# A change to a kernel

A Trainium2 kernel in raw Bass. Each change is traced through the code before it is run; then its result is given, and at the end why.

## The inputs

From the reference program:

~~~python
kernel_name = 'mk_macaron_d4_jaxref_r8_1ab274'
~~~

The reference program's inputs, by name, type and shape:

~~~text
L0_attn_x: float32 [1, 2048, 128]
L0_attn_w_qkv: float32 [128, 384]
L0_attn_w_out: float32 [128, 128]
L0_attn_pos_bias: float32 [44, 16]
L0_attn_scale_embed: float32 [44, 8]
L0_attn_if_gain: float32 [16]
L0_ffn_w_gate: float32 [352, 128]
L0_ffn_w_up: float32 [352, 128]
L0_ffn_w_down: float32 [128, 352]
L1_attn_wq: float32 [128, 128]
L1_attn_bq: float32 [128]
L1_attn_wk: float32 [128, 128]
L1_attn_bk: float32 [128]
L1_attn_wv: float32 [128, 128]
L1_attn_bv: float32 [128]
L1_attn_wo: float32 [128, 128]
L1_attn_bo: float32 [128]
L1_ffn_wqkv: float32 [2, 128, 1536]
L1_ffn_q_scale: float32 [2, 64]
L1_ffn_k_scale: float32 [2, 64]
L1_ffn_wo: float32 [2, 512, 128]
L1_ffn_ln_g: float32 [2, 128]
L1_ffn_ln_b: float32 [2, 128]
L1_ffn_w1: float32 [2, 128, 682]
L1_ffn_b1: float32 [2, 682]
L1_ffn_w2: float32 [2, 341, 128]
L1_ffn_b2: float32 [2, 128]
L2_attn_Wq: float32 [128, 128]
L2_attn_bq: float32 [128]
L2_attn_Wk: float32 [128, 128]
L2_attn_bk: float32 [128]
L2_attn_Wv: float32 [128, 128]
L2_attn_bv: float32 [128]
L2_attn_Wo: float32 [128, 128]
L2_attn_bo: float32 [128]
L2_ffn_w_router: float32 [8, 128]
L2_ffn_w1: float32 [128, 2048]
L2_ffn_w2: float32 [2048, 128]
L3_attn_Wq: float32 [128, 128]
L3_attn_bq: float32 [128]
L3_attn_Wk: float32 [128, 128]
L3_attn_bk: float32 [128]
L3_attn_Wv: float32 [128, 128]
L3_attn_bv: float32 [128]
L3_attn_Wp: float32 [128, 128]
L3_attn_bp: float32 [128]
L3_attn_rel_bias_table: float32 [32, 16]
L3_ffn_Wr: float32 [128, 8]
L3_ffn_br: float32 [8]
L3_ffn_W1: float32 [8, 128, 512]
L3_ffn_b1: float32 [8, 512]
L3_ffn_W2: float32 [8, 512, 128]
L3_ffn_b2: float32 [8, 128]
~~~

## The kernel

This version passes the check below. Parts that the changes do not touch are left out, as marked.

~~~python
from contextlib import ExitStack
import numpy as np
import concourse.bass as bass
from concourse import mybir
ALU = mybir.AluOpType
ACT = mybir.ActivationFunctionType
AXX = mybir.AxisListType.X
F32 = mybir.dt.float32
BF16 = mybir.dt.bfloat16
I32 = mybir.dt.int32
N = 2048
NT = 16
# ... lines 13 to 18 left out
ONES = float(np.frombuffer(np.array([0x3F803F80], np.uint32).tobytes(), np.float32)[0])
def const_arrays():
    f = np.float32
    c = {}
    ident = np.eye(128, dtype=f)
# ... lines 24 to 66 left out
    neg = np.zeros((16, 2, 384), f)
# ... lines 68 to 77 left out
class Queue:
    def __init__(self, sem):
        self.sem, self.count, self.items, self.waited = sem, 0, [], {}
    def wait(self, *tokens):
        for t in tokens:
            if not t:
                continue
            if isinstance(t, list):
                self.wait(*t)
            elif self.waited.get(t[0].num, 0) < t[1]:
                self.waited[t[0].num] = t[1]
                self.items.append(lambda e, t=t: e.wait_ge(t[0], t[1]))
    def do(self, fn, *tokens):
        self.wait(*tokens)
        self.count += 1
        self.items.append(lambda e: fn(e).then_inc(self.sem, 1))
        return (self.sem, self.count)
    def now(self):
        return (self.sem, self.count) if self.count else None
    def tt(self, o, a, b, op, *w):
        return self.do(lambda e: e.tensor_tensor(o, a, b, op), *w)
    def ts(self, o, a, s1, s2, op0, op1, *w):
# ... lines 100 to 104 left out
    def red(self, o, a, op, *w, neg=None, mag=None):
        return self.do(lambda e: e.tensor_reduce(o, a, AXX, op, negate=neg, apply_absolute_value=mag), *w)
    def copy(self, o, a, *w):
        return self.do(lambda e: e.tensor_copy(o, a), *w)
    def act(self, o, a, f, *w, bias=0.0, scale=1.0, acc=None):
        return self.do(lambda e: e.activation(o, a, f, bias=bias, scale=scale, accum_out=acc), *w)
    def fill(self, o, v, *w):
        return self.do(lambda e: e.memset(o, v), *w)
    def recip(self, o, a, *w):
        return self.do(lambda e: e.reciprocal(o, a), *w)
    def mm(self, parts, *w):
        def fn(e):
            for o, l, r, a, z in parts:
                last = e.matmul(o, l, r, start=a, stop=z, skip_group_check=True)
            return last
        return self.do(fn, *w)
    def tr(self, parts, ident, *w):
        def fn(e):
            for o, a in parts:
                k = a.shape[0]
                last = e.transpose(o, a, ident[0:k, 0:k])
            return last
        return self.do(fn, *w)
class DmaSem:
    def __init__(self, sem):
        self.sem, self.count = sem, 0
    def load(self, q, o, a, *w):
        q.wait(*w)
        self.count += 16
        q.items.append(lambda e: e.dma_start(o, a).then_inc(self.sem, 16))
        return (self.sem, self.count)
class Arena:
    def __init__(self, t, size):
        self.t, self.size, self.at = t, size, 0
# ... lines 139 to 157 left out
def bc(a, shape, *at):
    for x in at:
        a = a.unsqueeze(x)
    return a.broadcast_to(list(shape))
class Prog:
    pass
def build(nc, I, out, scr):
    ctx = ExitStack()
    with ctx:
        def sb(name, n):
            return ctx.enter_context(nc.sbuf_tensor(name, [128, n], F32))
        def sem(name):
            return ctx.enter_context(nc.semaphore(name))
        g = Prog()
        g.I, g.scr = I, scr
        g.X = shaped(sb("X", 2048)[:, :], (NT, 128))
        g.XN = shaped(sb("XN", 2048)[:, :], (NT, 128))
        g.XT = sb("XT", 2052)
        g.C = sb("C", 128 * 4 + 16 + 128)
        g.identb = ctx.enter_context(nc.sbuf_tensor("identb", [128, 128], BF16))
        g.st = shaped(sb("st", 96)[:, :], (NT, 6))
        g.mv = shaped(sb("mv", 32)[:, :], (NT, 2))
# ... lines 180 to 182 left out
        g.ar = Arena(sb("AR", 41500), 41500)
        ps = ctx.enter_context(nc.psum_tensor("ps", [128, 4096], F32))
        g.ps = ps
        g.bank = [ps[:, 512 * b:512 * b + 512] for b in range(8)]
        g.free = [None] * 8
        g.early = {}
        V, A, G, P, S = (Queue(sem(n)) for n in ("s_dve", "s_act", "s_pool", "s_pe", "s_sp"))
        g.V, g.A, g.G, g.P, g.S = V, A, G, P, S
# ... lines 191 to 193 left out
        g.d_st = [DmaSem(sem("d_st%d" % i)) for i in range(2)]
        g.d_ms = [DmaSem(sem("d_ms%d" % i)) for i in range(4)]
# ... lines 196 to 199 left out
        g.ident, g.anti, g.shift, g.carry = (g.C[:, 128 * i:128 * i + 128] for i in range(4))
# ... lines 201 to 205 left out
        stages = [l0_ffn, l0_attn, l0_ffn, l1_ffn, l1_attn, l1_ffn,
# ... lines 207 to 212 left out
        S.wait(t, *[(d.sem, d.count) for d in [g.d_scr] + g.d_ps])
        block = ctx.enter_context(nc.Block())
        @block.vector
        def _(e):
# ... lines 217 to 219 left out
        def _(e):
# ... lines 221 to 223 left out
        def _(e):
# ... lines 225 to 227 left out
        def _(e):
# ... lines 229 to 231 left out
        def _(e):
# ... lines 233 to 235 left out
def barrier(g):
    tokens = [q.now() for q in (g.V, g.A, g.G, g.P)]
    for q in (g.V, g.A, g.G, g.P, g.S):
        q.wait(*tokens)
    g.free = [None] * 8
def statistics(g, src, c, *w):
    V, G = g.V, g.G
    ts = [V.do(lambda e, k=k: e.bn_stats(g.st[:, 4 * c + k, :], src[k]), *w) for k in range(4)]
# ... lines 244 to 266 left out
def turn(g, src, dst, ready, scale=None, bias=None, shifted=False, banks=(0, 1)):
    A, V, P = g.A, g.V, g.P
# ... lines 269 to 286 left out
def quant(g, dst, src, ng, m, *w):
    V, G = g.V, g.G
# ... lines 289 to 293 left out
    ts = V.ts(s, s, 1.0 / 6.0, 1e-12, ALU.mult, ALU.max, t)
# ... lines 295 to 303 left out
def l0_ffn(g):
    V, A, G, P, S = g.V, g.A, g.G, g.P, g.S
# ... lines 306 to 308 left out
        g.wr.at = 0
# ... lines 310 to 337 left out
    for c in range(4):
        x4 = g.XN[:, 4 * c:4 * c + 4, :].rearrange("p a (b k) -> p (a b) k", k=16)
        mm = [z[:, 0:32] for z in m[0]]
# ... lines 341 to 362 left out
    def down(c):
# ... lines 364 to 370 left out
        te = [g.free[6], g.free[7]]
        parts = []
# ... lines 373 to 379 left out
    def add(c):
        t = ty[c]
        xs = g.X[:, 4 * c:4 * c + 4, :].rearrange("p a b -> p (a b)")
# ... lines 383 to 391 left out
def l0_attn(g):
    V, A, G, P, S = g.V, g.A, g.G, g.P, g.S
    ar = g.ar
    I = g.I
# ... lines 396 to 438 left out
        for k, dst, o in ((0, QT, 0), (1, KT, PAD), (2, VT, PAD)):
# ... lines 440 to 445 left out
    g.free[2] = g.free[3] = [g.free[2], g.free[3]]
# ... lines 447 to 450 left out
    def score_steps(c):
# ... lines 452 to 459 left out
        def gather(j, first, last):
            gr, b = j // 8, j // 8 % 2
# ... lines 462 to 470 left out
        for gr in range(6):
# ... lines 472 to 480 left out
    def soft_steps(c):
        flat = "p a b -> p (a b)"
# ... lines 483 to 528 left out
    def value_steps(c):
        pair = {}
# ... lines 531 to 547 left out
        def close():
# ... lines 549 to 554 left out
            xs = g.X[:, 4 * c:4 * c + 4, :].rearrange("p a b -> p (a b)")
# ... lines 556 to 569 left out
def weave(*lists):
    order = sorted((a + (b - a) * (i + 0.5) / len(x), k, i) for k, (x, a, b) in enumerate(lists) for i in range(len(x)))
    for _, k, i in order:
        lists[k][0][i]()
def l1_ffn(g):
    V, A, G, P, S = g.V, g.A, g.G, g.P, g.S
    ar = g.ar
    I = g.I
# ... lines 578 to 583 left out
    XF = g.XN
    tx = tn
    for l in range(2):
        ar.at = mark
        g.wr.at = 0
# ... lines 589 to 606 left out
        rq = ar.f32(NT, 256)
        trot = [g.d_ms[c].load(S, rq[:, 4 * c:4 * c + 4, :],
# ... lines 609 to 612 left out
        SQ = ar.f32(1024)
# ... lines 614 to 619 left out
        PB = ar.f32(3, 8, 192)
        PT = ar.f32(8, 128)
        PTP = ar.f32(8, 128, parts=64)
        OT = ar.f32(2, 4, 128)
# ... lines 624 to 627 left out
        tz = [V.fill(g.XT[64:128, 0:1], 0.0), G.fill(KTA[:, :, 0:64], 0.0), G.fill(VP[:, 7, :], 0.0)]
        tT = turn(g, XF, g.XT, tx, shifted=True)
# ... lines 630 to 636 left out
        last = {"t2": None, "sq": None, "s": None}
        qkr, tkt, tqt, trn, te, tp, tv, tpt, tot, tnb, tpr, trq, txo = ({} for _ in range(13))
        h2free, gsfree, htfree = [None] * 2, [None] * 2, [None] * 2
        th2, txt, tht, tb2, txc, txn = ({} for _ in range(6))
        def scale_rotation(i):
            r4 = rq[:, i, :].rearrange("p (a b) -> p a b", a=4)
            trq[i] = G.tt(r4, r4, QS, ALU.mult, trot[i // 4], tw)
        def proj(i, j):
            b = bank()
            t = P.mm([(g.bank[b], g.XT[:, 128 * i:128 * i + 128], WQ[:, 512 * j:512 * j + 512], True, True)],
                     g.free[b], tT[i // 4], tT[max(0, i * 128 - 1) // 512], tz, tw)
            if j < 2:
                sq = A.act(SQ[:, 512 * j:512 * j + 512], g.bank[b], ACT.Square, t, last["sq"])
                tpr[i, j] = b, t, sq
            else:
                tv1 = A.act(VS[:, i % 7, :], g.bank[b], ACT.Copy, t, vfree[i % 7])
                tv2 = V.copy(VP[:, i % 8, :], g.bank[b][64:128, :], tv1, vpfree[i % 8], tz)
# ... lines 654 to 660 left out
        def rotate(i):
# ... lines 662 to 664 left out
            for j in range(2):
                b, t, sq = tpr[i, j]
                src = g.bank[b].rearrange("p (h d) -> p h d", h=8)
                o1 = QK[:, q2, 512 * j:512 * j + 512].rearrange("p (h d) -> p h d", h=8)
                o2 = T2[:, 512 * j:512 * j + 512].rearrange("p (h d) -> p h d", h=8)
                V.tt(o1, src, bc(r4[:, 2 * j, :], [128, 8, 64], 1), ALU.mult, t, sq, trq[i], qkfree[q2])
                V.tt(o2[:, :, 0:32], src[:, :, 32:64], bc(r4[:, 2 * j + 1, 0:32], [128, 8, 32], 1), ALU.mult, last["t2"])
                t = V.tt(o2[:, :, 32:64], src[:, :, 0:32], bc(r4[:, 2 * j + 1, 32:64], [128, 8, 32], 1), ALU.mult)
                g.free[b] = [t, sq]
                ta.append(t)
            tr = V.red(rn[:, r, :], SQ.rearrange("p (a b) -> p a b", b=64), ALU.add, tpr[i, 0][2], tpr[i, 1][2],
                       rnfree[r])
            last["sq"] = tr
            t1 = G.tt(QK[:, q2, :], QK[:, q2, :], T2, ALU.add, ta)
            last["t2"] = t1
            t = G.tt(rn[:, r, :], rn[:, r, :], g.half[:, :], ALU.pow, tr)
            t = G.ts(rn[:, r, :], rn[:, r, :], 1e12, None, ALU.min, None, t)
            ko = QK[:, q2, 512:1024].rearrange("p (h d) -> p h d", h=8)
            t2 = G.tt(ko, ko, bc(rn[:, r, 8:16], [128, 8, 64], 2), ALU.mult, t, t1)
            trn[i] = G.ts(rn[:, r, 0:8], rn[:, r, 0:8], 8.0, None, ALU.mult, None, t)
            qkr[i] = [t1, t2]
        def turn_q(i):
            b = bank()
            t = P.tr([(g.bank[b][:, 128 * k:128 * k + 128], QK[:, i % 3, 128 * k:128 * k + 128]) for k in range(4)],
                     g.ident, g.free[b], qkr[i])
            qkfree[i % 3] = t
            g.free[b] = tqt[i] = A.act(QT[:, i % 2, :, :].rearrange("p a b -> p (a b)"), g.bank[b], ACT.Copy, t,
                                       qtfree[i % 2])
        def turn_k(i):
            b = bank()
            t = P.tr([(g.bank[b][:, 128 * k:128 * k + 128], QK[:, i % 3, 512 + 128 * k:640 + 128 * k]) for k in range(4)],
                     g.ident, g.free[b], qkr[i])
            qkfree[i % 3] = t
            g.free[b] = tkt[i] = A.act(KTA[:, :, 64 + 128 * i:192 + 128 * i],
                                       g.bank[b].rearrange("p (a b) -> p a b", a=4), ACT.Copy, t)
        def place():
            return {h: g.bank[2 * (h % 2) + h // 4][:, 192 * (h // 2 % 2):192 * (h // 2 % 2) + 192] for h in range(8)}
        def scores(i):
            where = place()
            bnd = bc(band[:, 1 if i == 0 else 0, :], [128, 2, 192], 1)
            parts = [(g.bank[b][:, 0:384].rearrange("p (s k) -> p s k", s=2), g.identb[:, :], bnd, True, False)
                     for b in range(4)]
            for h in range(8):
                p = 64 * (h % 2)
                parts.append((where[h], QT[p:p + 64, i % 2, h // 2, :],
                              KTA[p:p + 64, h // 2, 128 * i:128 * i + 192], False, True))
            t = P.mm(parts, tqt[i], tkt[i], tkt.get(i - 1), last["s"], tband)
            qtfree[i % 2] = t
            v = g.ps[:, 0:2048].rearrange("p (a b) -> p a b", a=4)[:, :, 0:384].rearrange("p a (s k) -> p a s k", s=2)
            nv = nb[:, i % 2, :].rearrange("p (a s o) -> p o a s", a=2, s=2)
            for o in range(2):
                t = V.red(nv[:, o], v[:, 2 * o:2 * o + 2], ALU.max, t, nbfree[i % 2], neg=True)
            t = V.tt(nb[:, i % 2, :], nb[:, i % 2, :], rn[:, i % 4, 0:8], ALU.mult, t, trn[i])
            tnb[i] = t
        def exps(i, heads):
            where = place()
            for h in heads:
                te[i] = A.act(PB[:, i % 3, h, :], where[h], ACT.Exp,
                              tnb[i], pbfree[i % 3], scale=rn[:, i % 4, h:h + 1], bias=nb[:, i % 2, h:h + 1],
                              acc=rs[:, i % 3, h:h + 1])
            last["s"] = nbfree[i % 2] = rnfree[i % 4] = te[i]
        def exps0(i):
            exps(i, (0, 1, 2))
        def exps1(i):
            exps(i, (3, 4, 5))
        def exps2(i):
            exps(i, (6, 7))
        def divide(i):
            t = V.recip(rs[:, i % 3, :], rs[:, i % 3, :], te[i])
            tp[i] = V.tt(PB[:, i % 3, :, :], PB[:, i % 3, :, :], bc(rs[:, i % 3, :], [128, 8, 192], 2), ALU.mult, t)
        def turn_weights(i, k):
            b = bank()
            t = P.tr([(g.bank[b][:, 128 * h:128 * h + 128], PB[:, i % 3, 4 * k + h, 64:192]) for h in range(4)],
                     g.ident, g.free[b], tp[i])
            g.free[b] = A.act(PT[:, 4 * k:4 * k + 4, :].rearrange("p a b -> p (a b)"), g.bank[b],
                              ACT.Copy, t, ptfree[0])
            tpt.setdefault(i, []).append(g.free[b])
            b = bank()
            t = P.tr([(g.bank[b][0:64, 128 * h:128 * h + 128], PB[:, i % 3, 4 * k + h, 0:64]) for h in range(4)],
                     g.ident, g.free[b])
            g.free[b] = V.copy(PTP[:, 4 * k:4 * k + 4, :].rearrange("p a b -> p (a b)"),
                               g.bank[b][0:64, :], t, ptfree[0])
            tpt[i].append(g.free[b])
# ... lines 748 to 752 left out
        def values(i):
# ... lines 754 to 756 left out
            for n in range(16):
                h = n // 4 * 2 + n % 2
                o = g.bank[b][64 * (h % 2):64 * (h % 2) + 64, 128 * (h // 2):128 * (h // 2) + 128]
                if n % 4 < 2:
                    parts.append((o, VS[:, i % 7, 64 * h:64 * h + 64], PT[:, h, :], True, False))
                else:
                    parts.append((o, VP[:, vp, 64 * h:64 * h + 64], PTP[:, h, :], False, True))
            t = P.mm(parts, g.free[b], tpt[i], tv[i], tv.get(i - 1), tz)
            ptfree[0] = vfree[i % 7] = vpfree[vp] = t
            g.free[b] = tot[i] = A.act(OT[:, i % 2, :, :].rearrange("p a b -> p (a b)"), g.bank[b], ACT.Copy, t,
                                       otfree[i % 2])
        def outward(i):
            b = bank()
            t = P.mm([(g.bank[b][:, 0:128], OT[:, i % 2, k, :], WO[:, k, :], k == 0, k == 3) for k in range(4)],
                     tot[i], g.free[b])
            otfree[i % 2] = t
            g.free[b] = txo[i] = V.tt(XF[:, i, :], g.bank[b][:, 0:128], XF[:, i, :], ALU.add, t, tT)
        def shift(c):
            own = XF[:, 4 * c:4 * c + 4, :]
            to = [txo[i] for i in range(4 * c, 4 * c + 4)]
            txc[c] = G.copy(XC[:, c, :], XF[:, 4 * c + 3, 64:128], to)
            t1 = G.copy(H2[:, c % 2, :, 0:64], own[:, :, 0:64], to, h2free[c % 2])
# ... lines 779 to 782 left out
            if c:
                parts.append((o[:, 0, :], g.carry, XC[:, c - 1, :], False, True))
            tm = P.mm(parts, to, g.free[b], txc.get(c - 1))
            g.free[b] = t = A.act(H2[:, c % 2, :, 64:128], o, ACT.Copy, tm, h2free[c % 2])
            tb2[c] = G.tt(own, own, bc(B2, [128, 4, 128], 1), ALU.add, tm, txc[c], t1, tw)
            four = [H2[:, c % 2, k, :] for k in range(4)]
            th2[c] = center(g, four, four, c, statistics(g, four, c, t, t1))
        def turn_h(c):
            b = bank()
            t = P.tr([(g.bank[b][:, 128 * k:128 * k + 128], H2[:, c % 2, k, :]) for k in range(4)], g.ident, th2[c],
                     g.free[b])
            h2free[c % 2] = t
            g.free[b] = txt[c] = A.act(g.XT[:, 512 * c:512 * c + 512], g.bank[b], ACT.Identity, t, scale=LG[:, 0:1],
                                       bias=LG[:, 1:2])
        def up(c):
            tht[c] = []
            rh = g.XT[:, 512 * c:512 * c + 512]
            for m in range(3):
                r, n = min(128, 341 - 128 * m), (3 * c + m) % 2
                b1, b0 = bank(), bank()
                t1 = P.mm([(g.bank[b1][0:r, :], W1[:, 341 + 128 * m:341 + 128 * m + r], rh, True, True)], txt[c],
                          g.free[b1])
                t0 = P.mm([(g.bank[b0][0:r, :], W1[:, 128 * m:128 * m + r], rh, True, True)], g.free[b0])
# ... lines 806 to 810 left out
                tht[c].append(t)
        def down(c):
# ... lines 813 to 816 left out
            for k in range(4):
                for m in range(3):
                    r = min(128, 341 - 128 * m)
                    parts.append((g.bank[b][:, 128 * k:128 * k + 128], HT[0:r, c % 2, m, 128 * k:128 * k + 128],
                                  W2[0:r, m, :], m == 0, m == 2))
            htfree[c % 2] = t = P.mm(parts, tht[c], g.free[b])
            xs = XF[:, 4 * c:4 * c + 4, :].rearrange("p a b -> p (a b)")
            g.free[b] = t = V.tt(xs, g.bank[b], xs, ALU.add, t, tb2[c])
# ... lines 825 to 829 left out
        order = ((proj_q, 0), (proj_k, 0), (rotate, 0), (scores, 3), (proj_v, 0), (divide, 4), (turn_k, 2),
# ... lines 831 to 833 left out
        for i in range(NT + 10):
            if i + 1 < NT:
                scale_rotation(i + 1)
            for step, lag in order:
                if 0 <= i - lag < NT:
                    step(i - lag)
            for step, lag in ((down, 13), (up, 12), (turn_h, 11), (shift, 10)):
                if i >= lag and (i - lag) % 4 == 0 and i - lag < NT:
                    step((i - lag) // 4)
        barrier(g)
        tx = [None] * 16
def attn8(g, pre, names, scale, causal):
    V, A, G, P, S = g.V, g.A, g.G, g.P, g.S
    ar = g.ar
    I = g.I
    W = ar.f32(6 if causal else 4, 128)
    bqk = ar.f32(4 if causal else 2)
    bvb = ar.f32(2, 128)
    for k in range(len(names)):
        g.d_w.load(S, W[:, k, :], I[pre + names[k]])
    g.d_w.load(S, bqk, I[pre + "bqk"])
    tw = g.d_w.load(S, bvb, I[pre + "bvo"])
    SK = ar.bf16(2, 2, 4, 2048)
    VV = ar.f32(NT, 16, 9)
    AO = g.XN
    MX = ar.f32(2, 4, 4, 4)
    MN = ar.f32(2, 16)
    MR = ar.f32(2, 16)
    MP = ar.bf16(2, 3, 16)
    MT = ar.bf16(2, 512)
    OT = ar.f32(2, 512)
    RD = ar.f32(2, 4, 4)
    thb = None
    if causal:
        HBB = ar.bf16(4, 16, 256)
        antib = ar.bf16(128)
        V.copy(antib, g.anti)
    mark = ar.at
    ring = 3 if causal else 4
    F = ar.f32(ring, 512)
    R = ar.f32(ring, 512)
    CP = ar.bf16(ring, 3, 512)
    if causal:
        F2 = ar.f32(ring, 512)
        HB = ar.f32(16, 256)
        g.wr.at = 0
        ROT = g.wr.f32(2, 2048)
        trot = g.d_r.load(S, ROT, I["c_rot8"])
    tn = normalize(g, g.X, g.XN)
# ... lines 883 to 890 stand in the diff
        g.d_b.load(S, hot, I["c_hot"])
        g.d_b.load(S, neg, I["c_neg"])
        t = g.d_b.load(S, tab, I["L3_attn_rel_bias_table"])
        t0 = P.mm([(g.bank[6][0:16, 0:384], tab, hot[:, 0:384], True, True)], t, g.free[6])
        t1 = P.mm([(g.bank[7][0:16, 0:384], tab, hot[:, 384:768], True, True)], g.free[7])
        t0 = V.tt(neg[:, 0:384], neg[:, 0:384], g.bank[6][0:16, 0:384], ALU.add, t0)
        t1 = V.tt(neg[:, 384:768], neg[:, 384:768], g.bank[7][0:16, 0:384], ALU.add, t1)
        g.free[6], g.free[7] = t0, t1
        t = g.d_scr.load(S, g.scr["bias"], neg, t0, t1)
        S.wait(t)
        tneg = t
        src = g.scr["bias"]
        def load_bias(v, t):
            for h in range(16):
                ap = bass.AP(src.tensor, src.offset + h * 768 + v * 384, [[1, 128], [1, 256]])
                tl = g.d_h.load(S, HB[:, h, :], ap, t)
            return tl
        tl = load_bias(0, None)
    ff = [None] * ring
    tscr = []
    tf = {}
    def project(m):
        c, k = divmod(m, 2)
        b, n = 2 + k, m % ring
        cols = slice(512 * c, 512 * c + 512)
        t = P.mm([(g.bank[b], W[:, k, :], g.XT[:, cols], True, True)], g.free[b], tT[c], tw)
        t = A.act(F[:, n, :], g.bank[b], ACT.Identity, t, ff[n], bias=bqk[:, k:k + 1])
        g.free[b] = t
        if causal:
            t2 = P.mm([(g.bank[b + 2], W[:, 4 + k, :], g.XT[:, cols], True, True)], g.free[b + 2])
            t2 = A.act(F2[:, n, :], g.bank[b + 2], ACT.Identity, t2, ff[n], bias=bqk[:, 2 + k:3 + k])
            g.free[b + 2] = t2
            t = V.tt(F[:, n, :], F[:, n, :], ROT[:, 0, cols], ALU.mult, t, trot)
            t2 = G.tt(F2[:, n, :], F2[:, n, :], ROT[:, 1, cols], ALU.mult, t2, trot, tones[-1])
            t = [t, t2]
        tf[m] = t
    def part(m):
        c, k = divmod(m, 2)
        n = m % ring
        t = tf[m]
        if causal:
            t = V.tt(F[:, n, :], F[:, n, :], F2[:, n, :], ALU.add, t)
        t1 = A.act(CP[:, n, 0, :], F[:, n, :], ACT.Copy, t)
        t = V.tt(R[:, n, :], F[:, n, :], CP[:, n, 0, :], ALU.subtract, t1)
        tf[m] = t
    def part2(m):
        c, k = divmod(m, 2)
        n = m % ring
        t = A.act(CP[:, n, 1, :], R[:, n, :], ACT.Copy, tf[m])
        t = V.tt(CP[:, n, 2, :], R[:, n, :], CP[:, n, 1, :], ALU.subtract, t)
        ff[n] = g.d_ps[n].load(S, g.scr["parts"][k, :, :, 512 * c:512 * c + 512].rearrange("a p t -> p a t"),
                               CP[:, n, :, :], t)
        tscr.append(ff[n])
    def bias_part(n):
        nonlocal thb, tl
        if n == 0:
            thb = A.act(HBB[:, 3, :, :], HB, ACT.Copy, tl)
            tl = load_bias(1, thb)
        elif n == 1:
            tl = A.act(HBB[:, 0, :, :], HB, ACT.Copy, tl)
            tl = V.tt(HB, HB, HBB[:, 0, :, :], ALU.subtract, tl)
        else:
            tl = A.act(HBB[:, 1, :, :], HB, ACT.Copy, tl)
            thb = V.tt(HBB[:, 2, :, :], HB, HBB[:, 1, :, :], ALU.subtract, tl)
    for m in range(10):
        if causal and m in (3, 7, 9):
            bias_part({3: 0, 7: 1, 9: 2}[m])
        if m >= 2:
            part2(m - 2)
        if m < 8:
            project(m)
        if 1 <= m < 9:
            part(m - 1)
    tall = tscr[-ring:]
    tov = G.fill(VV[:, :, :, 8:9], 1.0, G.now())
    tvv = []
    def project_v(i):
        b = 4 + i % 2
        t = P.mm([(g.bank[b][:, 0:128], g.XT[:, 128 * i:128 * i + 128], W[:, 2, :], True, True)], g.free[b], tT[i // 4])
        g.free[b] = V.tt(VV[:, i, :, 0:8], g.bank[b][:, 0:128].rearrange("p (h d) -> p h d", h=16),
# ... lines 971 to 1146 stand in the diff
    for c in range(4):
        b = 2 + c % 2
        t = P.mm([(g.bank[b][:, 128 * k:128 * k + 128], g.XT[:, 512 * c + 128 * k:512 * c + 128 * k + 128], W[:, 3, :],
                   True, True) for k in range(4)], tT[c], g.free[b])
        xs = g.X[:, 4 * c:4 * c + 4, :].rearrange("p a b -> p (a b)")
        g.free[b] = V.tt(xs, g.bank[b], xs, ALU.add, t, tb)
        settled(g, c, g.free[b])
def l1_attn(g):
    attn8(g, "L1a_", ("wq", "wk", "wv", "wo"), 0.25, False)
def l3_attn(g):
    attn8(g, "L3a_", ("wq", "wk", "wv", "wo", "wqr", "wkr"), 8.0 ** -0.5, True)
def l2_attn(g):
    V, A, G, P, S = g.V, g.A, g.G, g.P, g.S
    ar = g.ar
    I = g.I
    W = ar.f32(4, 128)
    bq = ar.f32(2)
    bb = ar.f32(3, 128)
    sc = ar.f32(NT, 2)
    for k, n in enumerate(("wq", "wk", "wv", "wo")):
        g.d_w.load(S, W[:, k, :], I["L2a_" + n])
    g.d_w.load(S, bq, I["L2a_bq"])
    g.d_w.load(S, bb, I["L2a_bb"])
    tw = g.d_w.load(S, sc, I["c_sc"])
    QT = ar.f32(2048)
    KV = ar.f32(2, 256)
    VO = ar.f32(NT, 130)
    KS = ar.f32(NT, 2, 128)
    R4 = ar.f32(2, 144)
    T1 = ar.f32(2, 144)
    T3 = ar.f32(2, 144)
    tn = normalize(g, g.X, g.XN)
    tT = turn(g, g.XN, g.XT, tn)
    to = G.fill(VO[:, :, 128:130], 1.0)
    tq = []
    for c in range(4):
        b = 2 + c % 2
        t = P.mm([(g.bank[b], W[:, 0, :], g.XT[:, 512 * c:512 * c + 512], True, True)], tT[c], g.free[b], tw)
        g.free[b] = A.act(QT[:, 512 * c:512 * c + 512], g.bank[b], ACT.Relu, t, bias=bq[:, 0:1])
        tq.append(g.free[b])
    kvf = [None, None]
    tk = []
    for i in range(NT):
        b = 4 + i % 2
        t = P.mm([(g.bank[b][:, 0:256], g.XT[:, 128 * i:128 * i + 128],
                   W[:, 1:3, :].rearrange("p a b -> p (a b)"), True, True)], g.free[b], tT[i // 4])
        t1 = V.tt(KV[:, i % 2, 0:128], g.bank[b][:, 0:128], bb[:, 0, :], ALU.add, t, kvf[i % 2])
        t2 = V.tt(VO[:, i, 0:128], g.bank[b][:, 128:256], bb[:, 1, :], ALU.add)
        g.free[b] = t2
        for k in range(2):
            t = V.ts(KS[:, i, k, :], KV[:, i % 2, 0:128], 0.0, sc[:, i, k:k + 1], ALU.max, ALU.mult, t1)
        kvf[i % 2] = t
        tk += [t, t2]
    for k in range(2):
        t = P.mm([(g.bank[6 + k][:, 0:129], KS[:, i, k, :], VO[:, i, 0:129], i == 0, i == NT - 1) for i in range(NT)],
                 g.free[6 + k], tk, to)
        V.tt(R4[:, k, 0:128], g.bank[6 + k][:, 0:128], g.blk8, ALU.mult, t)
        g.free[6 + k] = tr4 = V.ts(R4[:, k, 128:144], g.blk, g.bank[6 + k][:, 128:129], None, ALU.mult, None)
    tf = [None, None]
    tao = []
    for i in range(NT):
        b = 2 + i % 2
        q = i % 2
        t = P.mm([(g.bank[b][:, 0:288], QT[:, 128 * i:128 * i + 128], R4.rearrange("p a b -> p (a b)"), True, True)],
                 g.free[b], tq, tr4)
        t = V.ts(T1[:, q, :], g.bank[b][:, 0:144], sc[:, i, 0:1], None, ALU.mult, None, t, tf[q])
        t = V.stt(T3[:, q, :], g.bank[b][:, 144:288], sc[:, i, 1:2], T1[:, q, :], ALU.mult, ALU.add, t)
        g.free[b] = t
        t = V.ts(T3[:, q, 128:144], T3[:, q, 128:144], 1e-4, None, ALU.max, None, t)
        t = V.recip(T3[:, q, 128:144], T3[:, q, 128:144], t)
        t = V.tt(g.XN[:, i, :].rearrange("p (h d) -> p h d", h=16), T3[:, q, 0:128].rearrange("p (h d) -> p h d", h=16),
                 bc(T3[:, q, 128:144], [128, 16, 8], 2), ALU.mult, t, tT)
        tf[q] = t
        tao.append(t)
    tb = G.tt(g.X, g.X, bc(bb[:, 2, :], [128, NT, 128], 1), ALU.add, tn, tw)
    g.P.wait(tk)
    tT = turn(g, g.XN, g.XT, tao)
    for c in range(4):
        b = 4 + c % 2
        t = P.mm([(g.bank[b][:, 128 * k:128 * k + 128], g.XT[:, 512 * c + 128 * k:512 * c + 128 * k + 128], W[:, 3, :],
                   True, True) for k in range(4)], tT[c], g.free[b])
        xs = g.X[:, 4 * c:4 * c + 4, :].rearrange("p a b -> p (a b)")
        g.free[b] = V.tt(xs, g.bank[b], xs, ALU.add, t, tb)
        settled(g, c, g.free[b])
def moe(g, nf, top2):
    V, A, G, P, S = g.V, g.A, g.G, g.P, g.S
    ar = g.ar
    I = g.I
# ... lines 1235 to 1253 left out
    L = ar.f32(NT, 8)
    L2 = ar.f32(NT, 8)
    m = ar.f32(NT)
    BE = ar.f32(NT, 64)
    TM = ar.f32(NT, 64)
    tn = normalize(g, g.X, g.XN)
    tT = turn(g, g.XN, g.XT, tn)
    t = P.mm([(g.bank[2][:, 8 * i:8 * i + 8], g.XT[:, 128 * i:128 * i + 128], WR, True, True) for i in range(NT)],
             tT, tw, g.free[2])
    lg = g.bank[2][:, 0:128].rearrange("p (i e) -> p i e", e=8)
    if top2:
        t = V.copy(L, lg, t)
    else:
        t = V.tt(L, lg, bc(BR, [128, NT, 8], 1), ALU.add, t, tw)
    g.free[2] = t
    s8, s88 = [128, NT, 8], [128, NT, 8, 8]
    t = V.red(m, L, ALU.max, t)
    t = V.tt(L, L, bc(m, s8, 2), ALU.subtract, t)
    t = A.act(L, L, ACT.Exp, t)
    t = V.red(m, L, ALU.add, t)
    t = V.recip(m, m, t)
    t = V.tt(L, L, bc(m, s8, 2), ALU.mult, t)
    be = BE.rearrange("p i (e j) -> p i e j", e=8)
    tm = TM.rearrange("p i (e j) -> p i e j", e=8)
    pe, pj = bc(L, s88, 3), bc(L, s88, 2)
    last = t
    for i in range(NT):
        t = V.tt(be[:, i], pj[:, i], pe[:, i], ALU.is_gt, last)
        t2 = V.tt(tm[:, i], pj[:, i], pe[:, i], ALU.is_equal)
    t = V.tt(TM, TM, bc(LT[:, 0, :, :].rearrange("p a b -> p (a b)"), [128, NT, 64], 1), ALU.mult, t2, tw)
    t = V.tt(BE, BE, TM, ALU.add, t)
    tr = V.red(L2.rearrange("p i e -> p (i e)"), BE.rearrange("p i (e j) -> p (i e) j", e=8), ALU.add, t)
    if top2:
        t = V.stt(L2, L2, 1.5, L, ALU.is_lt, ALU.mult, tr)
        t = V.red(m, L2, ALU.add, t)
        t = V.recip(m, m, t)
        t = V.ts(m, m, 0.5, None, ALU.mult, None, t)
        tg = V.tt(L2, L2, bc(m, s8, 2), ALU.mult, t)
    else:
        t = V.tt(BE, BE, bc(LT[:, 1, :, :].rearrange("p a b -> p (a b)"), [128, NT, 64], 1), ALU.add, tr)
        for i in range(NT):
            t2 = V.tt(tm[:, i], be[:, i], pj[:, i], ALU.mult, t)
        t2 = V.red(BE[:, :, 0:8], TM.rearrange("p i (e j) -> p i e j", e=8), ALU.add, t2, t)
        t3 = V.ts(BE[:, :, 8:16], L2, 0.5, None, ALU.is_lt, None, t)
        t = V.ts(BE[:, :, 0:8], BE[:, :, 0:8], 0.8, None, ALU.is_lt, None, t2)
        t = V.tt(BE[:, :, 0:8], BE[:, :, 0:8], BE[:, :, 8:16], ALU.max, t, t3)
        t = V.tt(L2, BE[:, :, 0:8], L, ALU.mult, t)
        tg = V.ts(L2, L2, 0.5, None, ALU.mult, None, t)
    hf = {}
    n = 0
    txs = [None] * NT
    for e in range(8):
        for c in range(4):
            th = []
            for m1 in range(nf):
                b = n % 4
                n += 1
                t = P.mm([(g.bank[b], W1[:, e, 128 * m1:128 * m1 + 128], g.XT[:, 512 * c:512 * c + 512], True, True)],
# ... lines 1312 to 1315 left out
                elif m1 % 2 or e == 0:
                    t = A.act(o, g.bank[b], ACT.Relu, t, hf.get((m1, c)), bias=B1[:, e, m1:m1 + 1])
                else:
                    t = V.ts(o, g.bank[b], B1[:, e, m1:m1 + 1], 0.0, ALU.add, ALU.max, t, hf.get((m1, c)))
                g.free[b] = t
                th.append(t)
# ... lines 1322 to 1326 left out
    if not top2:
        for c in range(4):
            b = c % 2
            t = P.tr([(g.bank[b][0:8, 128 * k:128 * k + 128], L2[:, 4 * c + k, :]) for k in range(4)], g.ident,
                     tg, g.free[b])
            g.free[b] = A.act(GT[:, 512 * c:512 * c + 512], g.bank[b][0:8, :], ACT.Copy, t)
            t = g.free[b]
            b = 6 + c % 2
            t = P.mm([(g.bank[b][:, 128 * k:128 * k + 128], GT[:, 512 * c + 128 * k:512 * c + 128 * k + 128], B2,
                       True, True) for k in range(4)], t, g.free[b])
            xs = g.X[:, 4 * c:4 * c + 4, :].rearrange("p a b -> p (a b)")
            g.free[b] = V.tt(xs, g.bank[b], xs, ALU.add, t, txs[4 * c:4 * c + 4])
            settled(g, c, g.free[b])
def moe_down(g, what, HT, W2, L2, nf, hf, tg, txs):
    e, c, th = what
    b = 4 + (4 * e + c) % 4
    parts = []
    for k in range(4):
        for m1 in range(nf):
            parts.append((g.bank[b][:, 128 * k:128 * k + 128], HT[:, m1, 512 * c + 128 * k:512 * c + 128 * k + 128],
                          W2[:, e, m1, :], m1 == 0, m1 == nf - 1))
    t = g.P.mm(parts, th, g.free[b])
# ... lines 1349 to 1354 left out
    g.free[b] = txs[4 * c + 3]
# ... lines 1356 to 1361 left out
def lay_out(x):
    a = {k: np.ascontiguousarray(v) for k, v in x.items()}
    rep = lambda v: np.ascontiguousarray(np.broadcast_to(v, (128,) + v.shape))
    o = {}
    o["L0_attn_x"] = np.ascontiguousarray(a["L0_attn_x"].reshape(NT, 128, 128).transpose(1, 0, 2))
# ... lines 1367 to 1385 left out
    for pre, src, names, tr in (("L1a_", "L1_attn_", ("wq", "wk", "wv", "wo"), True),
                                ("L3a_", "L3_attn_", ("Wq", "Wk", "Wv", "Wp"), False),
                                ("L2a_", "L2_attn_", ("Wq", "Wk", "Wv", "Wo"), True)):
        for d, n in zip(("wq", "wk", "wv", "wo"), names):
            w = a[src + n]
            o[pre + d] = np.ascontiguousarray(w.T) if tr else w
            if src == "L3_attn_" and d in ("wq", "wk"):
                o[pre + d + "r"] = np.ascontiguousarray(w[:, half8])
        bo = a[src + ("bp" if src == "L3_attn_" else "bo")]
        if pre == "L2a_":
            o[pre + "bq"] = np.ascontiguousarray(np.stack([a[src + "bq"], a[src + "bq"]], 1))
            o[pre + "bb"] = rep(np.stack([a[src + "bk"], a[src + "bv"], bo], 0))
        else:
            b4 = [a[src + "bq"], a[src + "bk"]]
            if src == "L3_attn_":
                b4 += [v[half8] for v in b4]
            o[pre + "bqk"] = np.ascontiguousarray(np.stack(b4, 1))
            o[pre + "bvo"] = rep(np.stack([a[src + "bv"], bo], 0))
# ... lines 1404 to 1414 left out
def program(nc, arrays):
    named, I = {}, {}
    for name, v in arrays.items():
        named["in_" + name] = v
        I[name] = nc.dram_tensor("in_" + name, v.shape, mybir.dt.from_np(v.dtype), kind="ExternalInput").ap()
    out = nc.dram_tensor("out_0", (128, NT, 128), F32, kind="ExternalOutput").ap()
    scr = {"parts": nc.dram_tensor("scr_parts", (2, 3, 128, 2048), BF16, kind="Internal").ap(),
           "bias": nc.dram_tensor("scr_bias", (16, 768), F32, kind="Internal").ap()}
    build(nc, I, out, scr)
    return named
def kernel(**inputs):
# ... lines 1426 to 1431 left out
    return np.ascontiguousarray(got.transpose(1, 0, 2)).reshape(1, N, 128)
~~~

## The check

Each version is built for the chip and then run in the instruction-level simulator with its race detector on. The run must end, and the outputs must be finite and agree with the reference within bounds. A version can fail by a data race, a semaphore race, a deadlock, NaN or inf, wrong values, a read of memory that it has not written, or a refusal by the build. The simulator fills memory that was never written with NaN and refuses most reads of bytes that still belong to an earlier tile.

## Change 1, to the kernel above

~~~diff
--- before.py
+++ after.py
@@ -883,8 +883,12 @@
     tT = turn(g, g.XN, g.XT, tn)
     tones = []
     for s in range(2):
-        for kind, v in ((1, ONES), (0, 0.0)):
-            tones.append(G.fill(SK[64:67, s, kind, :, :].rearrange("p a b -> p (a b)").bitcast(F32), v, G.now()))
+        for o in range(2):
+            G.fill(SK[32 + 32 * (o + 1):35 + 32 * (o + 1), s, 1, o:4:2, :].bitcast(F32), ONES, G.now())
+            G.fill(SK[32 + 32 * (o + 1):35 + 32 * (o + 1), s, 0, o:4:2, :].bitcast(F32), 0.0, G.now())
+        for kind in range(2):
+            tones.append(G.fill(SK[32:64, s, kind, 1:4:2, :].bitcast(F32), 0.0, G.now()))
+    tones = [tones[1], tones[3]]
     if causal:
         xn = VV.rearrange("p a b c -> p (a b c)")
         hot, neg, tab = xn[0:32, 0:768], xn[0:16, 768:1536], xn[0:32, 1536:1552]
@@ -971,176 +975,246 @@
                          bvb[:, 0, :].rearrange("p (h d) -> p h d", h=16), ALU.add, t, tw)
         tvv.append(g.free[b])
     PAIRS = [(0, 0), (0, 1), (1, 0), (1, 1), (0, 2), (2, 0), (1, 2), (2, 1), (2, 2)]
+    ROWS = ((0, 8, 16, 24, 32, 40, 48, 56, 67), (64, 72, 80, 88, 99, 0, 8, 16, 24))
+    ALL = ((0, 75), (0, 107))
+    SOME = ((0, 64), (64, 107))
+    MAXROW = (64, 96)
     tload = {}
     skf = [None, None]
+    def max_fill(s, kind, v, *w):
+        for o in range(2):
+            t = G.fill(SK[MAXROW[o]:MAXROW[o] + 3, s, kind, o:4:2, :].bitcast(F32), v, *w)
+        return t
     def load(gr):
         s = gr % 2
-        S.wait(*tall, skf[s])
-        S.wait(tones[2 * s + 1])
-        for kind in range(2):
+        S.wait(*tall, skf[s], tones[s])
+        for kind in (1, 0):
             for n, pr in enumerate(PAIRS):
-                row = 8 * n if n < 8 else 67
-                src = g.scr["parts"][kind, pr[kind], 32 * gr:32 * gr + 32, :].rearrange("(h d) t -> d h t", d=8)
-                t = g.d_st[s].load(S, SK[row:row + 8, s, kind, :, :], src)
-        tload[gr] = [t, tones[2 * s + 1]] if gr < 2 else [
-            t, G.fill(SK[64:67, s, 0, :, :].rearrange("p a b -> p (a b)").bitcast(F32), 0.0, skf[s], G.now())]
+                for o in range(2):
+                    row = ROWS[o][n]
+                    src = g.scr["parts"][kind, pr[kind], 32 * gr:32 * gr + 32, :].rearrange("(h d) t -> d h t", d=8)
+                    t = g.d_st[s].load(S, SK[row:row + 8, s, kind, o:4:2, :], src[:, o:4:2, :])
+        tload[gr] = [t, tones[s]] if gr < 2 else [t, max_fill(s, 0, 0.0, skf[s], G.now())]
     PB = HB.rearrange("p a b -> p (a b)").rearrange("p (a b) -> p a b", a=4) if causal else ar.f32(4, 1024)
     load(0)
     for i in range(NT):
         project_v(i)
     load(1)
-    mxf, mpf, otf = [None] * 2, [None] * 2, [None] * 2
+    O = 4
+    stages = [(gr, qc) for gr in range(4) for qc in range(4)]
+    last_kt = [4 * qc + 3 if causal else NT - 1 for gr, qc in stages]
+    mxf, mpf, mtf, otf = ([None] * 2 for _ in range(4))
     pbf = [thb] * 4
-    r1 = [0]
-    npb = [0]
-    tm = {}
-    tpv = {}
-    stages = [(gr, qc) for gr in range(4) for qc in range(4)]
-    def max_parts(n, st):
-        qc = stages[n][1]
-        i = 4 * qc + st % 4
-        keys = 128 * (i + 1) if causal else N
-        return [(n, st, kc) for kc in range((keys + 511) // 512)]
-    def max_step(n, st, kc):
+    tm, te, tot = {}, {}, {}
+    ring = [0]
+    def max_bank():
+        b = 5 + ring[0] % 3
+        ring[0] += 1
+        return b
+    def keys_of(n, st):
+        return 128 * (4 * stages[n][1] + st + 1) if causal else N
+    def max_step(n, h, st, kc):
         gr, qc = stages[n]
-        s = gr % 2
-        h, i = st // 4, 4 * qc + st % 4
-        keys = 128 * (i + 1) if causal else N
-        w = min(512, keys - 512 * kc)
-        b = 5 + r1[0] % 3
-        r1[0] += 1
+        s, i = gr % 2, 4 * qc + st
+        w = min(512, keys_of(n, st) - 512 * kc)
+        b = max_bank()
         near = []
         if causal:
             lo, hi = max(128 * (i - 1), 512 * kc), min(128 * (i + 1), 512 * kc + w)
             if hi > lo:
                 near = [(g.bank[b][:, lo - 512 * kc:hi - 512 * kc], antib,
                          HBB[:, 3, 4 * gr + h, lo - 128 * (i - 1):hi - 128 * (i - 1)], False, True)]
-        parts = [(g.bank[b][:, 0:w], SK[0:75, s, 0, h, 128 * i:128 * i + 128],
-                  SK[0:75, s, 1, h, 512 * kc:512 * kc + w], True, not near)]
+        r0, r1 = SOME[h % 2]
+        parts = [(g.bank[b][:, 0:w], SK[r0:r1, s, 0, h, 128 * i:128 * i + 128],
+                  SK[r0:r1, s, 1, h, 512 * kc:512 * kc + w], True, not near)]
         t = P.mm(parts + near, g.free[b], tload[gr], thb)
-        g.free[b] = V.red(MX[:, n % 2, h, st % 4, kc:kc + 1], g.bank[b][:, 0:w], ALU.max, t, mxf[n % 2])
-    def max_rows(n):
-        gr, qc = stages[n]
-        s = gr % 2
-        q = n % 2
-        last = V.now()
-        if causal:
-            nk = qc + 1
-        else:
-            nk = 4
+        g.free[b] = V.red(MX[:, n % 2, h, st, kc:kc + 1], g.bank[b][:, 0:w], ALU.max, t, mxf[n % 2])
+    def max_close(n):
+        q, nk = n % 2, (stages[n][1] + 1 if causal else 4)
         mv = MX[:, q, :, :, 0:nk].rearrange("p h i k -> p (h i) k")
-        t = V.red(MN[:, q, :], mv, ALU.max, last, neg=True)
+        t = V.red(MN[:, q, :], mv, ALU.max, V.now(), neg=True)
         mxf[q] = t
         t = V.copy(MP[:, q, 0, :], MN[:, q, :], t, mpf[q])
         t = V.tt(MR[:, q, :], MN[:, q, :], MP[:, q, 0, :], ALU.subtract, t)
         t = V.copy(MP[:, q, 1, :], MR[:, q, :], t)
-        t = V.tt(MP[:, q, 2, :], MR[:, q, :], MP[:, q, 1, :], ALU.subtract, t)
-        b = 5 + r1[0] % 3
-        r1[0] += 1
+        tm[n] = V.tt(MP[:, q, 2, :], MR[:, q, :], MP[:, q, 1, :], ALU.subtract, t)
+    def max_rows(n):
+        gr, qc = stages[n]
+        q, s = n % 2, gr % 2
+        b = max_bank()
         v = g.bank[b].bitcast(BF16)[0:12, 0:512]
         mp = MP[:, q, :, :].rearrange("p a b -> p (a b)")
-        t = P.tr([(v[:, 128 * i:128 * i + 128], mp[:, i:48:4]) for i in range(4)], g.identb, t, g.free[b])
+        t = P.tr([(v[:, 128 * i:128 * i + 128], mp[:, i:48:4]) for i in range(4)], g.identb, tm[n], g.free[b])
         mpf[q] = t
-        t = V.copy(MT[0:12, q, :], v, t, mtf[q])
-        g.free[b] = t
+        g.free[b] = t = V.copy(MT[0:12, q, :], v, t, mtf[q])
         for a in range(3):
-            tm[n] = g.d_ms[n % 4].load(S, SK[64 + a:65 + a, s, 0, :, 512 * qc:512 * qc + 512], MT[4 * a:4 * a + 4, q, :], t)
+            for h in range(4):
+                r = MAXROW[h % 2] + a
+                tm[n] = g.d_ms[n % 4].load(S, SK[r:r + 1, s, 0, h, 512 * qc:512 * qc + 512],
+                                           MT[4 * a + h:4 * a + h + 1, q, :], t)
         mtf[q] = tm[n]
-    mtf = [None, None]
-    O = 4
-    def exp_step(n, kt, us):
+    def low(n, kt):
+        return max(0, 128 * (kt - 4 * stages[n][1])) if causal else 0
+    def exp_step(n, kt, u, x):
         gr, qc = stages[n]
-        s = gr % 2
-        lo = 0
-        if causal:
-            if kt > 4 * qc + 3:
-                return
-            lo = max(0, 128 * (kt - 4 * qc))
-        w = 512 - lo
-        for u in us:
-            b = 2 * u
-            ts = []
-            for k in range(2):
-                h = 2 * u + k
-                o = g.bank[b + k][:, lo:512]
-                near = []
-                if causal:
-                    a, z = max(128 * kt, 512 * qc), min(128 * kt + 256, 512 * qc + 512)
-                    if z > a:
-                        near = [(g.bank[b + k][:, a - 512 * qc:z - 512 * qc], antib,
-                                 HBB[:, m, 4 * gr + h, a - 128 * kt:z - 128 * kt], False, m == 2)
-                                for m in range(3)]
-                ts.append(P.mm([(o, SK[0:75, s, 1, h, 128 * kt:128 * kt + 128],
-                                 SK[0:75, s, 0, h, 512 * qc + lo:512 * qc + 512], True, not near)] + near,
-                               g.free[b + k], tm[n], tload[gr], thb))
-            x = npb[0] % 4
-            npb[0] += 1
-            src = g.ps[:, 512 * b:512 * b + 1024].rearrange("p (a b) -> p a b", a=2)[:, :, lo:512]
-            dst = PB[:, x, :].rearrange("p (a b) -> p a b", a=2)[:, :, lo:512]
-            te = A.act(dst, src, ACT.Exp, ts, pbf[x], scale=scale)
-            g.free[b] = g.free[b + 1] = te
-            pend.append((n, kt, u, x, te, lo))
-    pend = []
-    def pv():
-        n, kt, u, x, te, lo = pend.pop(0)
-        gr, qc = stages[n]
-        last = (4 * qc + 3) if causal else NT - 1
-        parts = []
+        s, lo, b = gr % 2, low(n, kt), 2 * u
+        ts = []
         for k in range(2):
             h = 2 * u + k
-            parts.append((g.bank[O][32 * h:32 * h + 9, lo:512], VV[:, kt, 4 * gr + h, :],
-                          PB[:, x, 512 * k + lo:512 * k + 512], kt == 0, kt == last))
-        t = P.mm(parts, te, g.free[O] if kt == 0 else None, tvv, tov)
-        pbf[x] = t
-        if kt == last and u == 1:
-            finish(n, t)
-    def finish(n, t):
+            near = []
+            if causal:
+                a, z = max(128 * kt, 512 * qc), min(128 * kt + 256, 512 * qc + 512)
+                if z > a:
+                    near = [(g.bank[b + k][:, a - 512 * qc:z - 512 * qc], antib,
+                             HBB[:, m, 4 * gr + h, a - 128 * kt:z - 128 * kt], False, m == 2)
+                            for m in range(3)]
+            r0, r1 = ALL[h % 2]
+            ts.append(P.mm([(g.bank[b + k][:, lo:512], SK[r0:r1, s, 1, h, 128 * kt:128 * kt + 128],
+                             SK[r0:r1, s, 0, h, 512 * qc + lo:512 * qc + 512], True, not near)] + near,
+                           g.free[b + k], tm[n], tload[gr], thb))
+        src = g.ps[:, 512 * b:512 * b + 1024].rearrange("p (a b) -> p a b", a=2)[:, :, lo:512]
+        dst = PB[:, x, :].rearrange("p (a b) -> p a b", a=2)[:, :, lo:512]
+        te[n, kt, u] = A.act(dst, src, ACT.Exp, ts, pbf[x], scale=scale)
+        g.free[b] = g.free[b + 1] = te[n, kt, u]
+    def value_step(n, kt, xs):
+        gr, lo = stages[n][0], low(n, kt)
+        parts = [(g.bank[O][32 * h:32 * h + 9, lo:512], VV[:, kt, 4 * gr + h, :],
+                  PB[:, xs[h // 2], 512 * (h % 2) + lo:512 * (h % 2) + 512], kt == 0, kt == last_kt[n])
+                 for h in range(4)]
+        t = P.mm(parts, te[n, kt, 0], te[n, kt, 1], g.free[O] if kt == 0 else None, tvv, tov)
+        pbf[xs[0]] = pbf[xs[1]] = t
+        if kt == last_kt[n]:
+            q = n % 2
+            if stages[n][1] == 3:
+                skf[stages[n][0] % 2] = t
+                if stages[n][0] + 2 < 4:
+                    load(stages[n][0] + 2)
+            g.free[O] = tot[n] = A.act(OT[:, q, :], g.bank[O], ACT.Copy, t, otf[q])
+    def finish(n):
         gr, qc = stages[n]
-        q = n % 2
-        if qc == 3:
-            skf[gr % 2] = t
-        t = V.copy(OT[:, q, :], g.bank[O], t, otf[q])
-        g.free[O] = t
-        b = 5 + r1[0] % 3
-        r1[0] += 1
+        q, b = n % 2, max_bank()
         t = P.tr([(g.bank[b][:, 128 * k:128 * k + 128], OT[:, q, 128 * k:128 * k + 128]) for k in range(4)],
-                 g.ident, t, g.free[b])
+                 g.ident, tot[n], g.free[b])
         otf[q] = t
         v = g.bank[b].rearrange("p (i h d) -> p i h d", i=4, h=4)
         t = V.recip(RD[:, q, :, :], v[:, :, :, 8], t)
-        for i in range(4):
-            g.free[b] = V.tt(AO[:, 4 * qc + i, 32 * gr:32 * gr + 32].rearrange("p (h d) -> p h d", h=4),
-                             v[:, i, :, 0:8], bc(RD[:, q, i, :], [128, 4, 8], 2), ALU.mult, t)
-        if qc == 3 and gr + 2 < 4:
-            load(gr + 2)
+        g.free[b] = V.tt(AO[:, 4 * qc:4 * qc + 4, 32 * gr:32 * gr + 32].rearrange("p i (h d) -> p i h d", h=4),
+                         v[:, :, :, 0:8], bc(RD[:, q, :, :], [128, 4, 4, 8], 3), ALU.mult, t)
     V.fill(g.bank[O], 0.0, g.free[O])
     g.free[O] = V.now()
-    steps = [(n, kt, u) for n in range(16) for kt in range(4 * stages[n][1] + 4 if causal else 16) for u in range(2)]
-    ahead = []
-    at = 0.0
-    for n in range(16):
-        size = 2.0 * (4 * stages[n][1] + 4 if causal else 16)
-        items = [x for st in range(16) for x in max_parts(n, st)]
-        ahead += [(at + size * (k + 1) / len(items), max_step, x) for k, x in enumerate(items)]
-        at += size
-        ahead.append((at, max_rows, (n,)))
-    done = 0
-    def run_ahead(to):
-        nonlocal done
-        while done < len(ahead) and ahead[done][0] <= to:
-            ahead[done][1](*ahead[done][2])
-            done += 1
-    def lead(j):
-        return min(40, 9 + 2.75 * j if causal else 33 + j / 4)
-    run_ahead(lead(0))
-    for j, x in enumerate(steps):
-        exp_step(x[0], x[1], [x[2]])
-        run_ahead(lead(j) + j + 0.5)
-        if len(pend) > 2:
-            pv()
-        run_ahead(lead(j) + j + 1)
-    while pend:
-        pv()
+    def plan():
+        exps = [(n, kt, u) for n in range(16) for kt in range(last_kt[n] + 1) for u in range(2)]
+        vals = [(n, kt) for n in range(16) for kt in range(last_kt[n] + 1)]
+        maxes = [[(h, st, kc) for st in range(4) for kc in range((keys_of(n, st) + 511) // 512)
+                  for h in (0, 1)] + [(h, st, kc) for st in range(4)
+                                      for kc in range((keys_of(n, st) + 511) // 512) for h in (2, 3)]
+                 for n in range(16)]
+        flat = [(n,) + x for n in range(16) for x in maxes[n]]
+        left = [len(x) for x in maxes]
+        bank = [0.0, 0.0, 0.0]
+        LAT, SWITCH = 0.1, 0.09
+        pe = act = dve = 0.0
+        mode, pair = None, None
+        rows_at, rows_ready, closed, out_ready = {}, {}, {}, {}
+        adone, vdone = [], []
+        ne = nv = nm = 0
+        ofree = 0.0
+        order = []
+        rows_due, fin_due = [], []
+        while nv < len(vals) or fin_due or rows_due:
+            cand = []
+            free = bank[ring_sim[0] % 3]
+            if rows_due:
+                cand.append((max(pe, closed[rows_due[0]] + LAT, free), 0, "r"))
+            if fin_due:
+                cand.append((max(pe, out_ready[fin_due[0]] + LAT, free), 1, "f"))
+            if ne < len(exps):
+                n, kt, u = exps[ne]
+                if n in rows_ready and ne // 2 - nv < 3:
+                    r = max(pe, rows_ready[n])
+                    if ne >= 2:
+                        r = max(r, adone[ne - 2] + LAT)
+                    cand.append((r, 2 + max(0.0, act - pe), "e"))
+            if nv < len(vals) and 2 * nv + 1 < ne:
+                n, kt = vals[nv]
+                r = max(pe, adone[2 * nv + 1] + LAT)
+                if kt == 0:
+                    r = max(r, ofree + LAT)
+                cand.append((r, 2 + (0.6 if ne // 2 - nv >= 2 else 1.2), "v"))
+            cur = exps[min(ne, len(exps) - 1)][0]
+            if nm < len(flat) and flat[nm][0] <= cur + 1:
+                cand.append((max(pe, free), 2 + max(0.0, dve - pe), "m"))
+            soon = min(c[0] for c in cand)
+            now = [c for c in cand if c[0] <= soon + 0.03]
+            start, _, what = min(now, key=lambda c: (c[1], c[0]))
+            new_mode = {"e": 0, "r": 0, "f": 0, "v": 1, "m": 2}[what]
+            if mode is not None and new_mode != mode:
+                start += SWITCH
+            mode = new_mode
+            if what == "e":
+                n, kt, u = exps[ne]
+                w = 512 - low(n, kt)
+                pe = start + 2 * w / 2400.0 + 0.01
+                if causal and kt >= 4 * stages[n][1] - 1:
+                    pe += 0.6
+                act = max(act, pe + LAT)
+                if ne // 2 >= 2 and ne // 2 - 2 < len(vdone):
+                    act = max(act, vdone[ne // 2 - 2] + LAT)
+                act += 0.172 + 2 * w / 1200.0
+                adone.append(act)
+                order.append(("e", n, kt, u, ne % 4))
+                ne += 1
+            elif what == "v":
+                n, kt = vals[nv]
+                pe = start + 4 * (512 - low(n, kt)) / 2400.0 + 0.01
+                vdone.append(pe)
+                order.append(("v", n, kt, ((2 * nv) % 4, (2 * nv + 1) % 4)))
+                nv += 1
+                if kt == last_kt[n]:
+                    act = max(act, pe + LAT) + 0.6
+                    ofree = out_ready[n] = act
+                    fin_due.append(n)
+            elif what == "m":
+                n, h, st, kc = flat[nm]
+                w = min(512, keys_of(n, st) - 512 * kc)
+                if pair is not None and pair[1] != h % 2 and order[-1][0] == "m":
+                    pe = max(pair[0], start - w / 2400.0) + w / 2400.0 + 0.01
+                    pair = None
+                else:
+                    pair = (start, h % 2)
+                    pe = start + w / 2400.0 + 0.01
+                if causal and 512 * kc + w > 128 * (4 * stages[n][1] + st - 1):
+                    pe += 0.13
+                dve = max(dve, pe + LAT) + 0.065 + w / 960.0
+                bank[ring_sim[0] % 3] = dve + LAT
+                ring_sim[0] += 1
+                order.append(("m", n, h, st, kc))
+                nm += 1
+                left[n] -= 1
+                if not left[n]:
+                    dve += 0.9
+                    closed[n] = dve
+                    rows_due.append(n)
+                    order.append(("c", n))
+            elif what == "r":
+                n = rows_due.pop(0)
+                pe = start + 0.35
+                dve = max(dve, pe + LAT) + 0.6
+                bank[ring_sim[0] % 3] = dve + LAT
+                ring_sim[0] += 1
+                rows_ready[n] = dve + 3.0
+                order.append(("r", n))
+            else:
+                n = fin_due.pop(0)
+                pe = start + 0.5
+                dve = max(dve, pe + LAT) + 0.7
+                bank[ring_sim[0] % 3] = dve + LAT
+                ring_sim[0] += 1
+                order.append(("f", n))
+        return order
+    ring_sim = [0]
+    for x in plan():
+        {"e": exp_step, "v": value_step, "m": max_step, "c": max_close, "r": max_rows, "f": finish}[x[0]](*x[1:])
     tao = [V.now()] * NT
     tb = G.tt(g.X, g.X, bc(bvb[:, 1, :], [128, NT, 128], 1), ALU.add, tw, G.now())
     tT = turn(g, AO, g.XT, tao)
~~~

### Trace

1. The diff in order.
 - Fills: `SK` rows 64:67 (even heads) and 96:99 (odd heads) per slot `s`, ones in kind 1 and zeros in kind 0. Rows 32:64 of odd heads become zero. `tones` shrinks to two tokens.
 - `load`: split by head parity through `ROWS`, 36 DMAs per group on `d_st[s]`, kind 1 first. `max_fill` covers groups 2 and 3.
 - `max_step`: contracts rows 0:64 or 64:107 into banks 5 to 7.
 - `max_close` and `max_rows`: split apart, with 12 DMAs per stage on `d_ms`.
 - `exp_step`: slot `x` is passed in. `value_step`: four heads per call, waiting on both `te`. The final copy of bank 4 moves to the Scalar queue.
 - `finish`: one 4-D multiply.
 - `plan()`: a host-side simulation replaces `pend`/`ahead` and fixes the issue order.

2. Are all contracted rows written? Even heads read 0:75: rows 0..63 from eight pairs, 64..66 filled, 67..74 from the ninth. Odd heads read 0:107: rows 0..31 hold pairs 5 to 8, 32..63 are zero, 64..95 hold pairs 0 to 3, 96..98 are filled and 99..106 hold pair 4. All nine pairs occur once per parity and no row is unwritten. The fills start at partitions 64, 96 and 32.

3. Do the fills reach their readers? Each initial fill waits `G.now()`, so they chain. `tones[1]` and `tones[3]` are the last fills for s=0 and s=1, and `tload[gr] = [t, tones[s]]` carries them. In `max_fill` the second fill does not wait for the first, but its count is one higher and needs both increments. The `bitcast(F32)` on a strided 3-D view has an even plane step (2048 bf16) and a contiguous last dimension, so the bytes divide evenly.

4. Does `max_step` see zeros in rows 96..98 of kind 0? Stage n writes its own 512 columns only in `max_rows(n)`. That transpose waits `tm[n]`, which follows `V.now()` over all of the stage's reductions, hence all its matmuls. Columns of other stages are still zero. Using fewer pairs only changes the subtracted maximum, and the same value enters numerator and ones column, so it divides out.

5. Row tiles: 0:64 and 64:107 are different row tiles of the array and may run concurrently. The Trainium skill's PSUM page says different row tiles must not write one bank at once. Successive steps take banks 5, 6, 7 in rotation, and reuse waits `g.free[b]`, a Vector reduction that itself waited for the earlier matmul. The `near` matmul spans all 128 rows, overlapping both tiles. No conflict found.

6. `d_ms`: stage n issues 12 DMAs, 192 counts, and `tm[n]` is the last total. Stage n+4 reuses the semaphore. Its DMAs follow a copy that waits `mtf[q]` = `tm[n+2]`, whose own copy waited on `tm[n]`, so increments of two stages never mix. Destination `[1, 512]` matches source `MT[4a+h:4a+h+1, q, :]`.

7. `load(gr+2)` is called on the last value step with `skf` set. Stage 8 maxima need `cur` at least 7, long after the values of stage 3, so `tload[2]` exists. `ring = [0]` rebinds the integer only after `project`, `part` and `tall` have used it.

8. The `PB` ring: four slots. Exp number `ne` writes slot `ne % 4`. Value `nv` reads slots `(2*nv) % 4` and `(2*nv+1) % 4`. Exp 2k therefore overwrites the slot of exp 2k-4, whose reader is value k-2. `pbf[x]` is set inside `value_step`, so value k-2 must be issued before exp 2k. Does `plan` enforce that? Its test is `ne // 2 - nv < 3`. With ne=2k and nv=k-2 the difference is 2, so exp 2k is allowed. In the smallest case, ne=4 and nv=0 passes, with `pbf[0]` still `thb`. The model line `ne // 2 - 2 < len(vdone)` also skips its delay when the value is missing.

9. Could the costs keep that order from appearing anyway? At difference 2, a value costs 2.6 and an exp costs 2 + (act - pe). For full 512-wide exps, act ends at least 0.1 + 0.172 + 0.853 = 1.125 past pe, so the value normally wins. One max step adds about 0.3 to pe, leaving about 0.8, still above 0.6. The non-causal middle trips thus mostly escape.

10. Causal layer, last key tile of a stage: `low` = 384, w = 128. The exp adds 0.172 + 0.213 = 0.385 to act, and pe grows by 0.107 + 0.01 + 0.6 = 0.717 because of the `near` term. Take stage 3 (qc=3), kt=15, with exps 2k-2 and 2k-1.
 - At ne=2k-2, nv=k-2 the difference is 1 and the value costs 3.2, so both exps go first while act - pe is below 1.2.
 - PE is slower than ACT here, so act = pe + 0.1 + 0.385 = pe + 0.485 after exp 2k-1.
 - Exp 2k belongs to stage 4, key tile 0. It needs `adone[2k-2]+LAT`, about pe - 0.13, already past. It also needs `rows_ready[4]`, and stage 4 has qc=0, so its 16 short maxima were allowed throughout stage 3.
 - Exp cost is 2.485 against 2.6 for value k-2. The exp is picked, or a max step first, which lowers the exp cost further.
 
 The same pattern returns at stages 7 to 8 and 11 to 12. Tile kt = 4qc+2 (w=256) leaves act - pe = 0.7, so one max step in between is enough there too.

11. What does the emitted order mean? Exp 2k is `A.act(dst, src, ACT.Exp, ts, pbf[x])` with `pbf[x]` the token of value k-4. `ts` is its own score matmuls, issued on PE before value k-2. Value k-2 later reads `PB[:, xs[...]]` after waiting for `te` of exps 2k-4 and 2k-3. Nothing orders the new Scalar write against that matmul's read of the same bytes. The old loop drained `pend` above two entries, which kept writer and reader in order; that bound is gone.

12. Remaining places. `finish` reads one PSUM operand and one SBUF operand, with three free dimensions. `g.free[O]` from the Scalar copy is waited on at `kt == 0`. `O` is read only after `t` of the last value. Nothing further turns up.

13. Weighing: the row layout, fills and semaphores hold. The slot bound in `plan` admits one pair too many for four `PB` slots, and the short causal tiles make the cost rule choose it. The hand run did not trace every clock value, so some doubt remains on whether it occurs. If it does, the unordered write and read on `PB` is met first, ahead of the wrong weights that would follow from it. The forecast is a data race.

Verdict before the run: it fails with a data race (chance of passing: 17 in 100).

### Result

The version failed with a data race.

~~~text
RaceCondition: Single-core race (core 0)
READ(AR) without proper synchronization with prior op WRITE(AR) which is Activation instruction #2216, but this READ is only synchronized with Activation instructions through #2215.
Prior Instruction I-15472 : ACT Activation wait:S[s_pe]>=4478 out=[dt.float32@AR_set+36948:[[41500, 128], [512, 2], [1, 256]]] in=[dt.float32@ps_set+256:[[4096, 128], [512, 2], [1, 256]], 0, 0.3535533905932738, 0] func=ActivationFunctionType.Exp  update:S[s_act]++1
Current Instruction I-32639 :  PE Matmult wait:S[s_pool]>=696 out=[dt.float32@ps_set+2048:[[4096, 9], [1, 512]]] in=[dt.float32@AR_set+36692:[[41500, 128], [1, 512]], dt.float32@AR_set+17412:[[41500, 128], [1, 9]]] start_tensor_calc=True stop_tensor_calc=False tile_size=(128, 32) tile_position=(0, 0) 
~~~

## Trying a fix

Step 8 found it. `WRITE(AR)`, #2216, is an exp with `lo` = 256; the read at 36692 is a `kt == 0` value matmul. 36948 - 256 = 36692 is one `PB` slot, rewritten first because `ne // 2 - nv < 3` admits it. The plan must issue value k-2 before exp 2k.

~~~diff
--- before.py
+++ after.py
@@ -1131,5 +1131,5 @@
             if ne < len(exps):
                 n, kt, u = exps[ne]
-                if n in rows_ready and ne // 2 - nv < 3:
+                if n in rows_ready and ne // 2 - nv < 2:
                     r = max(pe, rows_ready[n])
                     if ne >= 2:
~~~

Exps 2k and 2k+1 now need nv at least k-1, so value k-2 has set `pbf[x]` for both slots. The plan cannot starve: a difference of 2 gives ne >= 2*nv + 4, which makes a value a candidate. No count or space total grows. The emitted order shifts everywhere, so a hidden fault in the rotation of banks or in `MP`, `MT` and `OT` could surface, though their tokens recount correctly. Chance of passing: 87 in 100.

The patched version passed the check.

The run confirms the cause and the bound; the patched version was not run on a chip. The patch cures the fault: it keeps the change's layout and split steps. It gives up only exps queued a pair earlier, for which four slots had no room. The forecast's "The emitted order shifts everywhere" is false: the new gate bars an exp only where `ne // 2 - nv` is 2, so the order before exp 4 is untouched. No other printed place needs mending.

## Why change 1 failed

The rule comes from the code: `PB` has four slots, and exp `ne` writes slot `ne % 4`, so a writer may be issued only after the value that last read its slot. `pbf[x]` is set only inside `value_step`; an exp issued before it waits on a stale token. Before the change, the loop called `pv()` whenever `len(pend) > 2`, which set the token in time.

A chip would be harmed: the Scalar and Tensor engines order themselves only through semaphores, so value 0 could multiply tile 2's weights.

The trace in hindsight. Step 8 decided it: gate, slot map and `pbf[x]` were read correctly, and its smallest case, ne=4 with nv=0, is the pair in the message.

Step 10 looked for the pattern at later places, "Take stage 3 (qc=3), kt=15", going into stage 4, and "The same pattern returns at stages 7 to 8 and 11 to 12". With the arena likely starting at 0, the printed sizes (1028 for the weights, 16384 for `SK`) put `VV` at 17412, so the read is key tile 0 of group 0. The write two pairs later with `low` 256 is then tile 2 of stage 0, after pairs 512 and 384 wide. The step's arithmetic (0.385, 0.717, 0.485) recounts correctly.

Step 11's "the token of value k-4" does not hold for the reported pair: k is 2, so the token is still `thb`.

Step 3's "even plane step (2048 bf16)" is a slip: `o:4:2` takes every second head, so the step is 4096 bf16. It is still even, and the step's conclusion stands. Step 4's "Columns of other stages are still zero" does not hold for earlier stages of a group, whose `max_rows` has already written them; a `max_step` reads only its own stage's columns of kind 0, so that conclusion stands too.

The first result settles step 13's doubt whether the cost rule ever picks that order. The patched version passed with the layout, fills and semaphores as the trace had accepted them.

To carry over. When a host-side planner replaces a loop that bounded pending work, compare its run-ahead gate with the ring's slot count, and check that the reader which sets a slot's token is issued before the next writer asks for it.
